# A change to a kernel

A Trainium2 kernel in raw Bass. Each change is traced through the code before it is run; then its result is given, and at the end why.

## The inputs

From the reference program:

~~~python
kernel_name = 'mk_seq_postln_d1_jaxref_r4_7acbf6'
~~~

The reference program's inputs, by name, type and shape:

~~~text
L0_attn_x: float32 [8, 1024, 256]
L0_attn_norm_w: float32 [256]
L0_attn_W_in: float32 [1024, 256]
L0_attn_conv_w: float32 [512, 1, 4]
L0_attn_conv_b: float32 [512]
L0_attn_W_dt: float32 [512, 512]
L0_attn_b_dt: float32 [512]
L0_attn_W_B: float32 [16, 512]
L0_attn_W_C: float32 [16, 512]
L0_attn_A_log: float32 [512, 16]
L0_attn_D_param: float32 [512]
L0_attn_W_out: float32 [256, 512]
L0_attn_residual_scale: float32 []
L0_ffn_w_router: float32 [256, 8]
L0_ffn_w1: float32 [8, 256, 1024]
L0_ffn_b1: float32 [8, 1024]
L0_ffn_w2: float32 [8, 1024, 256]
L0_ffn_b2: float32 [8, 256]
~~~

## The kernel

This version passes the check below. Parts that the changes do not touch are left out, as marked.

~~~python
import numpy as np
import concourse.bass as bass
from concourse import mybir
from contextlib import ExitStack
F32 = mybir.dt.float32
I32 = mybir.dt.int32
U32 = mybir.dt.uint32
ALU = mybir.AluOpType
ACT = mybir.ActivationFunctionType
AX = mybir.AxisListType
B, L, DM, DI, NS = 8, 1024, 256, 512, 16
E, HF, CAP = 8, 1024, 768
T = 20
NB = 52
LP = NB * T
NC = 2 * NB
NQ = 2 * NC
CH = 704
def ok(j):
    return 0 <= j < NB
def ssm_phase(nc, d, YA, X2d, LGd, Bd, Cd):
    ctx = ExitStack()
    with ctx:
        def sb(name, shape, dt=F32):
            return ctx.enter_context(nc.sbuf_tensor(name, shape, dt))
        def sem(name):
            return ctx.enter_context(nc.semaphore(name))
        DA = sb("DA", [128, 4, 8, 4, 16, 11])
        H = sb("H", [128, 3, 4, CH])
        BB = sb("BB", [128, 2, 16, 4, 10])
        CB = sb("CB", [128, 2, 16, 4, 10])
        WIN = sb("WIN", [128, 2, 1024])
        WDT = sb("WDT", [128, 4, 512])
        WBC = sb("WBC", [128, 4, 64])
        WO = sb("WO", [128, 4, 256])
        WR = sb("WR", [128, 2, 8])
        ID = sb("ID", [128, 128])
        MEAN = sb("MEAN", [128, 128])
        CD = sb("CD", [128, 4, 4, 128])
        SM = sb("SM", [128, 96])
        AS = SM[:, 0:64].rearrange("p (a n) -> p a n", a=4)
        CW = SM[:, 64:80].rearrange("p (a k) -> p a k", a=4)
        PV = SM[:, 80:92].rearrange("p (k a) -> p k a", k=3)
        NW = SM[:, 92:94]
        SC = SM[:, 94:96]
        CST = sb("CST", [128, 4])
        XT = sb("XT", [128, 2, 2, 160])
        XN = sb("XN", [128, 2, 2, 160])
        RST = sb("RST", [128, 160])
        XB = sb("XB", [128, 4, 8, 23])
        TA = sb("TA", [128, 4, 8, 20])
        TB = sb("TB", [128, 4, 8, 20])
        XC = sb("XC", [128, 2, 4, 8, 20])
        DX = sb("DX", [128, 2, 4, 8, 21])
        DT = sb("DT", [128, 2, 4, 8, 20])
        SG = sb("SG", [128, 2, 4, 8, 21])
        Z = sb("Z", [128, 4, 8, 20])
        BS = sb("BS", [16, 2, 8, 10])
        CS = sb("CS", [64, 4, 8, 10])
        XR = sb("XR", [80, 2, 256])
        VV = sb("VV", [80, 2, 256])
        BN = sb("BN", [80, 2, 6])
        MVR = sb("MVR", [80, 2, 2])
        NM = sb("NME", [80, 2])
        SD = sb("SD", [80, 2])
        X2T = sb("X2T", [128, 4, 80])
        LGS = sb("LGS", [80, 2, 8])
        SQ = sb("SQ", [128, 4, 64])
        SN = sb("SN", [128, 2, 4])
        HALF = sb("HALF", [128, 4])
        FC = sb("FC", [128, 2, 4])
        CAR = sb("CAR", [128, 4, 64])
        PM = ctx.enter_context(nc.psum_tensor("PM", [128, 2048], F32))
        PAZ = ctx.enter_context(nc.psum_tensor("PAZ", [128, 1024], F32))
        PA, PZ = PAZ[:, 0:512], PAZ[:, 512:1024]
        BOTH = PAZ[:].rearrange("p (m n) -> p m n", m=2)[:, :, 0:320]
        YB = [ctx.enter_context(nc.psum_tensor(f"YB{i}", [128, 512], F32)) for i in range(2)]
# ... lines 78 to 93 left out
        s_nrm, s_ys, s_op, s_tr, s_lg = sem("nrm"), sem("ys"), sem("op"), sem("tr"), sem("lg")
        s_xc, s_u, s_sg, s_m1, s_ca, s_scan, s_red = (
            sem("xc"), sem("u"), sem("sg"), sem("m1"), sem("ca"), sem("scan"), sem("red"))
        s_z, s_v, s_bn, s_mv, s_lgs = sem("z"), sem("v"), sem("bn"), sem("mv"), sem("lgs")
        KD = 0.5 / (0.0495 + 1e-8)
        PRE_C, PRE_CV, PRE_W, N_PRE = 9, 27, 29, 34
# ... lines 100 to 106 left out
        W_ALL = 16 * len(loads)
        def U(c):
            return PM[:, 320 * (c % 2):320 * (c % 2) + 320].rearrange("p (a b t) -> p a b t", a=4, b=8)
        def DBX(u):
            return PM[:, 640 + CH * (u % 2):640 + CH * (u % 2) + CH]
        def YP(q):
            return YB[q % 2][:, 0:160]
        def NP(q):
            return YB[1 - q % 2][:, 256:384]
        def two(j):
            return 32 * (j // 2 + 1)
        def one(j):
            return 16 * (j // 2 + 1)
# ... lines 120 to 137 left out
        def wait_free(eng, users, i, k):
            for n in range(1, 3 * len(users)):
                w, m = i + (k - n) // len(users), (k - n) % len(users)
                ahead, done, value = users[m]
                if ok(w + ahead):
                    eng.wait_ge(done, value(w + ahead))
                    return
        def parts(j):
            lo, hi = max(T * j - 10, 0), min(T * j + 10, L)
            cut = min(hi, (lo // 128 + 1) * 128)
            return [(l, h, l - (T * j - 10)) for l, h in ((lo, cut), (cut, hi)) if h > l]
        def lg_done(j):
            return 16 * 8 * sum(len(parts(k)) for k in range(j))
        def lg_out(eng, j):
            eng.wait_ge(s_lgs, j + 1)
            for g in range(2):
                for b in range(4):
                    for l, h, r in parts(j):
                        eng.dma_start(LGd[l % 128:l % 128 + h - l, 8 * (4 * g + b) + l // 128, :],
                                      LGS[20 * b + r:20 * b + r + h - l, g, :]).then_inc(s_lgd, 16)
        def sync_program(eng):
# ... lines 159 to 161 left out
            for i in range(-4, NB + 3):
                for s in range(16):
# ... lines 164 to 170 left out
                    if u == 0 and 0 <= q + 1 < NQ:
# ... lines 172 to 174 left out
                        if p >= 2:
                            eng.wait_ge(s_m1, 4 * (p - 2) + 4)
                        eng.dma_start(BB[:, p % 2].rearrange("p n b t -> p (n b t)"),
                                      Bd[c, g].rearrange("n e -> (n e)").partition_broadcast(128)
# ... lines 179 to 193 left out
                        for to, done in ((X2d, s_x2d), (YA, s_ya)):
                            for g in range(2):
                                for b in range(4):
                                    r0 = LP * (4 * g + b) + T * j
                                    eng.dma_start(to[r0:r0 + T, :], VV[20 * b:20 * b + 20, g, :]).then_inc(done, 16)
                    if s == 11 and ok(i + 2):
                        j = i + 2
                        q0 = (2 * j) % 4
                        for gg in range(2):
                            eng.wait_ge(s_bcs, 4 * j + 1)
                            eng.dma_start(
                                Bd[2 * j:2 * j + 2, gg].rearrange("c n e -> n c e"),
                                BS[:, :, 4 * gg:4 * gg + 4, :].rearrange("n c b t -> n c (b t)")
                            ).then_inc(s_bd[j % 2], 16)
                            eng.wait_ge(s_bcs, 4 * j + 4)
                            eng.dma_start(
                                Cd[2 * j:2 * j + 2, gg].rearrange("c n e -> n c e"),
                                CS[32:48, q0:q0 + 2, 4 * gg:4 * gg + 4, :].rearrange("n c b t -> n c (b t)")
                            ).then_inc(s_cd[j % 2], 16)
                    if s == 14 and ok(i):
                        if i > 0:
                            eng.wait_ge(s_v, i)
                        for g in range(2):
                            for b in range(4):
                                eng.dma_start(XR[20 * b:20 * b + 20, g, :],
                                              d["xp"][4 * g + b, T * i:T * i + T, :]).then_inc(s_xr, 16)
            eng.wait_ge(s_x2d, 128 * NB)
            eng.wait_ge(s_ya, 128 * NB)
            for n in range(2):
                eng.wait_ge(s_bd[n], two(NB - 2 + n))
                eng.wait_ge(s_cd[n], two(NB - 2 + n))
        def scalar_program(eng):
            for dst, src in loads:
                eng.dma_start(dst, src).then_inc(s_wload, 16)
            eng.wait_ge(s_small, 32)
            eng.activation(AS, AS, ACT.Tanh, scale=0.5 / (5.0 + 1e-8)).then_inc(s_prea, 1)
            eng.wait_ge(s_prea, 1)
            eng.activation(AS, AS, ACT.Exp, scale=10.0).then_inc(s_prea, 1)
            eng.activation(SC[:, 1:2], SC[:, 0:1], ACT.Tanh, scale=0.5).then_inc(s_prea, 1)
            eng.wait_ge(s_pre, PRE_C)
            DUE = [0, 3, 3, 10, 12, 18, 19, 27, 35, 41, 43, 50, 56, 56, 58, 64, 64]
            def exp_a(j, n):
                v = DA[:, (2 * j + n // 2) % 4, 4 * (n % 2):4 * (n % 2) + 4].rearrange(
                    "p b a n t -> p (b a n) t")[:, :, 1:11]
                eng.activation(v, v, ACT.Exp, scale=16.0).then_inc(s_da, 1)
            for i in range(-4, NB + 3):
                for s in range(16):
                    q = 4 * i + s // 4
                    if s % 4 == 0 and 1 <= q <= NQ - 2:
                        eng.wait_ge(s_scan, 4 * q)
                        if q >= 2:
                            eng.wait_ge(s_nrm, q - 1)
                        eng.activation(SQ[:], H[:, (q - 1) % 3].rearrange(
                            "p u (a t) -> p u a t", t=11)[:, :, :, 10], ACT.Square).then_inc(s_hsq, 1)
                    if s == 0 and ok(i + 3):
                        j = i + 3
                        eng.wait_ge(s_xt[j % 2], one(j))
                        if ok(i):
                            eng.wait_ge(s_sg, i + 1)
                        elif ok(i + 1):
                            eng.wait_ge(s_xc, i + 2)
                        eng.activation(TB[:, 0:2].rearrange("p a b t -> p a (b t)"), XT[:, j % 2],
                                       ACT.Square).then_inc(s_sq, 1)
                    if s == 1 and ok(i + 3):
                        j = i + 3
                        eng.wait_ge(s_ssum, j + 1)
                        if ok(i + 2):
                            eng.wait_ge(s_br, 2 * j - 1)
                        if j > 0:
                            eng.wait_ge(s_xn, j)
                        eng.activation(RST[:], PA[:, 320:480], ACT.Copy).then_inc(s_ms, 1)
                    if s == 1 and ok(i + 2):
                        j = i + 2
                        eng.wait_ge(s_br, 2 * j + 2)
                        if j > 0:
                            eng.wait_ge(s_halo, j)
                        eng.activation(XB[:, :, :, 3:23].rearrange("p (m a) b t -> p m (a b) t", m=2),
                                       BOTH.rearrange("p m (n t) -> p m n t", t=20), ACT.Copy).then_inc(s_xb, 1)
                    if s == 5 and ok(i + 2):
                        j = i + 2
                        eng.wait_ge(s_cv, 2 * (j + 1))
                        if ok(i + 3):
                            eng.wait_ge(s_ssum, j + 2)
                        eng.activation(TB[:].rearrange("p (m a) b t -> p m (a b t)", m=2), BOTH, ACT.Tanh).then_inc(s_th, 1)
                    if s in (1, 3, 5) and ok(i):
                        exp_a(i, (s + 1) // 2)
                    if s == 9 and ok(i + 2):
                        j = i + 2
                        if j > 0:
                            eng.wait_ge(s_dt, j)
                        for n, (p, m) in enumerate(((PA, 1), (PZ, 0))):
                            eng.wait_ge(s_dtp, 2 * j + n + 1)
                            for a in range(2):
                                eng.activation(TA[:, 2 * m + a].rearrange("p b t -> p (b t)"),
                                               p[:, 160 * a:160 * a + 160], ACT.Exp,
                                               bias=PV[:, 1, 2 * m + a:2 * m + a + 1]).then_inc(s_ex, 1)
                        pv = PZ[:, 320:480].rearrange("p (b c t) -> p c b t", b=8, c=2)
                        q0 = (2 * j) % 4
                        if j >= 1:
# ... lines 293 to 296 left out
                        eng.activation(CS[32:48, q0:q0 + 2, :, 1:10], pv[32:48, :, :, 0:9],
                                       ACT.Copy).then_inc(s_bcs, 1)
                        eng.activation(CS[32:48, q0 + 1, :, 0:1], pv[32:48, 0, :, 9:10],
                                       ACT.Copy).then_inc(s_bcs, 1)
                        if j >= 1:
                            eng.wait_ge(s_cd[(j - 1) % 2], two(j - 1))
                        eng.activation(CS[32:48, (q0 + 2) % 4, :, 0:1], pv[32:48, 1, :, 9:10],
                                       ACT.Copy).then_inc(s_bcs, 1)
                    if s == 11 and ok(i - 2):
                        j = i - 2
                        eng.wait_ge(s_tr, j + 1)
                        if j > 0:
                            eng.wait_ge(s_lg, j)
                        eng.activation(X2T[:].rearrange("p a b -> p (a b)"), PA[:, 0:320],
                                       ACT.Copy).then_inc(s_x2t, 1)
                    if s == 12:
                        if ok(i + 2):
                            j = i + 2
                            eng.wait_ge(s_min, j + 1)
                            eng.activation(TA[:], TA[:], ACT.Ln, bias=CST[:, 3:4]).then_inc(s_ln, 1)
                        if ok(i + 3):
                            j = i + 3
                            eng.wait_ge(s_ms, j + 1)
                            eng.activation(RST[:], RST[:], ACT.Ln, bias=CST[:, 0:1]).then_inc(s_root, 1)
                        if ok(i + 2):
                            j = i + 2
                            eng.wait_ge(s_ln, j + 1)
                            eng.activation(TA[:], TA[:], ACT.Tanh, bias=CST[:, 2:3], scale=KD).then_inc(s_dth, 1)
                        if ok(i + 3):
                            j = i + 3
                            eng.wait_ge(s_root, j + 1)
                            eng.activation(RST[:], RST[:], ACT.Exp, scale=-0.5).then_inc(s_rs, 1)
                    if s == 14 and ok(i + 1):
                        j = i + 1
                        eng.wait_ge(s_gt, 2 * (j + 1))
                        if ok(i + 2):
                            eng.wait_ge(s_xc, j + 2)
                        eng.activation(TB[:].rearrange("p (m a) b t -> p m (a b t)", m=2), BOTH, ACT.Tanh,
                                       scale=0.5).then_inc(s_tg, 1)
                    if ok(i + 1):
                        j = i + 1
                        c0 = (2 * j) % 4
                        for n in range(DUE[s], DUE[s + 1]):
                            a, m = n // 16, n % 16
                            if n == 0:
                                eng.wait_ge(s_dt, j + 1)
                                if j == 0:
                                    eng.wait_ge(s_pre, N_PRE)
                                if j >= 2:
                                    eng.wait_ge(s_scan, 16 * (j - 1))
                            eng.activation(
                                DA[:, c0:c0 + 2, :, a, m, 1:11].rearrange("p c b t -> p b c t"),
                                DT[:, j % 2, a].rearrange("p b (c t) -> p b c t", c=2), ACT.Tanh,
                                scale=AS[:, a, m:m + 1]).then_inc(s_z64, 1)
                    if s == 15 and ok(i + 1):
                        eng.wait_ge(s_z64, 64 * (i + 2))
                        exp_a(i + 1, 0)
            lg_out(eng, NB - 1)
            eng.wait_ge(s_lgd, lg_done(NB))
        def vector_program(eng):
            eng.memset(MEAN[:], 1.0 / 256).then_inc(s_pre, 1)
            eng.memset(HALF[:], -0.5).then_inc(s_pre, 1)
            for col, val in enumerate((1e-6, 1e-5, -0.0505 * KD, 1.0)):
                eng.memset(CST[:, col:col + 1], val).then_inc(s_pre, 1)
            eng.memset(CS[:], 0.0).then_inc(s_pre, 1)
            eng.memset(XB[:, :, :, 0:3], 0.0).then_inc(s_pre, 1)
            eng.memset(SG[:, 0, :, :, 0:1], 0.0).then_inc(s_pre, 1)
            eng.wait_ge(s_small, 32)
            eng.tensor_scalar(CW, CW, 0.5, None, ALU.mult).then_inc(s_pre, 1)
            eng.tensor_scalar(PV[:, 0, :], PV[:, 0, :], 0.5, None, ALU.mult).then_inc(s_pre, 1)
            eng.wait_ge(s_pre, 11)
            for k in range(4):
                for a in range(4):
                    eng.tensor_scalar(CD[:, k, a], ID[:], CW[:, a, k:k + 1], None, ALU.mult).then_inc(s_pre, 1)
            eng.wait_ge(s_wload, W_ALL)
            for k in range(2):
                eng.tensor_scalar(WIN[:, k], WIN[:, k], NW[:, k:k + 1], None, ALU.mult).then_inc(s_pre, 1)
            eng.memset(DX[:, 0, :, :, 0:1], 0.0).then_inc(s_pre, 1)
            eng.memset(DA[:, :, :, :, :, 0:1].rearrange("p c b a n t -> p (c b a n) t"), 0.0).then_inc(s_pre, 1)
            eng.wait_ge(s_prea, 2)
            eng.tensor_scalar(AS, AS, -0.5 / (8.0 + 1e-8), None, ALU.mult).then_inc(s_pre, 1)
            eng.wait_ge(s_prea, 3)
            eng.tensor_scalar(SC[:, 0:1], SC[:, 1:2], 0.125, 0.125, ALU.mult, ALU.add).then_inc(s_pre, 1)
            eng.wait_ge(s_pre, N_PRE - 1)
            eng.tensor_scalar(WO[:], WO[:], SC[:, 0:1], None, ALU.mult).then_inc(s_pre, 1)
            def vw(t):
                return t.rearrange("p a b t -> p b a t")
            def dt_x(c):
                j, t = c // 2, slice(10 * (c % 2), 10 * (c % 2) + 10)
                eng.wait_ge(s_dt, j + 1)
                eng.wait_ge(s_xc, j + 1)
                if c >= 2:
                    eng.wait_ge(s_m1, 8 * (c - 1))
                eng.tensor_tensor(U(c), DT[:, j % 2, :, :, t], XC[:, j % 2, :, :, t], ALU.mult).then_inc(s_u, 1)
                if c == 0:
                    eng.wait_ge(s_u, 1)
                    eng.memset(U(0).rearrange("p a b t -> p (a b) t")[:, :, 0:9], 0.0).then_inc(s_u, 1)
            def mult(q, u):
                c, g = q // 2, q % 2
                if u == 0:
                    eng.wait_ge(s_bb[q % 2], one(q))
                    eng.wait_ge(s_u, c + 2)
                if 4 * q + u >= 2:
                    eng.wait_ge(s_scan, 4 * q + u - 1)
                eng.tensor_tensor(
                    DBX(u).rearrange("p (a n t) -> p a n t", a=4, n=16)[:, :, :, 1:11],
                    U(c)[:, :, 4 * g + u, :].unsqueeze(2).to_broadcast([128, 4, 16, 10]),
                    BB[:, q % 2, :, u, :].unsqueeze(1).to_broadcast([128, 4, 16, 10]), ALU.mult).then_inc(s_m1, 1)
            def carry(q, u):
                o = PM[:, 640:640 + 2 * CH].rearrange("p (a t) -> p a t", t=11)[:, :, 0]
                if 4 * q + u >= 2:
                    eng.wait_ge(s_scan, 4 * q + u)
                if q < 2:
                    eng.memset(o, 0.0).then_inc(s_ca, 1)
                else:
                    if u == 0:
                        eng.wait_ge(s_car, q - 1)
                    eng.tensor_copy(o, CAR[:, u:u + 2].rearrange("p u a -> p (u a)")).then_inc(s_ca, 1)
            def scan(q, u):
                eng.wait_ge(s_m1, 4 * q + u + 1)
                eng.wait_ge(s_ca, 2 * q + u // 2 + 1)
                if u == 0:
                    eng.wait_ge(s_da, q + 1)
                    if q >= 3:
                        eng.wait_ge(s_ys, 3 * (q - 2))
                a0 = DA[:, (q // 2) % 4, 4 * (q % 2) + u].rearrange("p a n t -> p (a n t)")
                eng.tensor_tensor_scan(H[:, q % 3, u], a0, DBX(u), 0.0, ALU.mult, ALU.add).then_inc(s_scan, 1)
            def norm_sum(q):
                eng.wait_ge(s_nrm, q + 1)
                if q >= 2:
                    eng.wait_ge(s_pow, q - 1)
                eng.tensor_reduce(SN[:, q % 2], NP(q).rearrange("p (u a) -> p u a", u=4), AX.X,
                                  ALU.add).then_inc(s_red, 1)
            def z_out(q):
                c, g = q // 2, q % 2
                j, cc = c // 2, c % 2
                o = vw(Z[:, :, 4 * g:4 * g + 4, 10 * cc:10 * cc + 10])
                yv = YP(q).rearrange("p (u a t) -> p u a t", u=4, a=4)
                eng.wait_ge(s_ys, 3 * (q + 1))
                if q % 4 == 0 and j > 0:
                    eng.wait_ge(s_op, j)
                    eng.wait_ge(s_sgh, j)
                eng.wait_ge(s_sg, j + 1)
                eng.tensor_tensor(o, yv, vw(SG[:, j % 2, :, 4 * g:4 * g + 4, 10 * cc:10 * cc + 10]),
                                  ALU.mult).then_inc(s_z, 1)
            for i in range(-4, NB + 3):
                live = ok(i)
                for s in range(16):
                    r, u = s // 4, s % 4
                    q = 4 * i + r
                    if s == 6 and ok(i + 2):
                        j = i + 2
                        eng.wait_ge(s_th, j + 1)
                        if j >= 2:
                            eng.wait_ge(s_dtp, 2 * (j - 1))
                            eng.wait_ge(s_dx, j - 1)
                        eng.scalar_tensor_tensor(
                            XC[:, j % 2].rearrange("p (m a) b t -> p m (a b t)", m=2),
                            TB[:].rearrange("p (m a) b t -> p m (a b t)", m=2), 1.0, BOTH,
                            ALU.add, ALU.mult).then_inc(s_xc, 1)
                    if live and u % 2 == 0:
                        mult(q, u)
                        carry(q, u)
                        mult(q, u + 1)
                    if u == 2 and 1 <= q <= NQ - 2:
                        norm_sum(q - 1)
                    if s == 2 and live:
                        dt_x(2 * i + 1)
                    if s == 6 and ok(i + 1):
                        dt_x(2 * i + 2)
                    if live:
                        scan(q, u)
                    if u == 0 and 0 <= q - 3 < NQ:
                        z_out(q - 3)
                    if s == 13 and ok(i - 1):
                        j = i - 1
                        eng.wait_ge(s_op, j + 1)
                        eng.wait_ge(s_xr, 128 * (j + 1))
                        if j > 0:
                            eng.wait_ge(s_x2d, 128 * j)
                            eng.wait_ge(s_ya, 128 * j)
                            eng.wait_ge(s_tr, j)
                        eng.scalar_tensor_tensor(
                            VV[:].rearrange("p a b -> p (a b)"), XR[:].rearrange("p a b -> p (a b)"), 2.0,
                            PZ[0:80, :], ALU.mult, ALU.add).then_inc(s_v, 1)
                        eng.wait_ge(s_v, j + 1)
                        for g in range(2):
                            eng.bn_stats(BN[:, g], VV[:, g]).then_inc(s_bn, 1)
                        eng.wait_ge(s_bn, 2 * (j + 1))
                        if j > 0:
                            eng.wait_ge(s_sd, j)
                        for g in range(2):
                            eng.bn_aggr(MVR[:, g], BN[:, g]).then_inc(s_mv, 1)
                    if s == 15 and ok(i + 1):
                        j = i + 1
                        eng.wait_ge(s_tg, j + 1)
                        if j >= 2:
                            eng.wait_ge(s_z, 4 * (j - 1))
                        eng.scalar_tensor_tensor(
                            SG[:, j % 2, :, :, 1:21].rearrange("p (m a) b t -> p m (a b) t", m=2),
                            TB[:].rearrange("p (m a) b t -> p m (a b) t", m=2), 1.0,
                            BOTH.rearrange("p m (n t) -> p m n t", t=20), ALU.add, ALU.mult).then_inc(s_sg, 1)
                    if s == 15 and ok(i - 2):
                        j = i - 2
                        eng.wait_ge(s_lg, j + 1)
                        if j > 0:
                            eng.wait_ge(s_lgd, lg_done(j))
                        eng.tensor_copy(LGS[:].rearrange("p a b -> p (a b)"), PA[0:80, 320:336]).then_inc(s_lgs, 1)
        def gpsimd_program(eng):
            eng.wait_ge(s_pre, PRE_CV)
            for i in range(-4, NB + 3):
                live = ok(i)
                for s in range(16):
                    r, u = s // 4, s % 4
                    q = 4 * i + r
                    if s == 5 and ok(i + 1):
                        j = i + 1
                        if j >= 2:
                            eng.wait_ge(s_ys, 12 * (j - 2) + 10)
                        eng.wait_ge(s_xc, j + 1)
                        eng.tensor_tensor(DX[:, j % 2, :, :, 1:21], XC[:, j % 2],
                                          PV[:, 2, :].unsqueeze(2).unsqueeze(3).to_broadcast([128, 4, 8, 20]),
                                          ALU.mult).then_inc(s_dx, 1)
                        if j > 0:
# ... lines 521 to 525 left out
                    if s == 14 and ok(i - 1):
                        j = i - 1
                        eng.wait_ge(s_mv, 2 * (j + 1))
                        eng.tensor_scalar(NM[:], MVR[:, :, 0], -1.0, 0.0, ALU.mult, ALU.add).then_inc(s_ve, 1)
                        eng.tensor_scalar(SD[:], MVR[:, :, 1], 1.0, 1e-5, ALU.mult, ALU.add).then_inc(s_ve, 1)
                        eng.wait_ge(s_ve, 2 * (j + 1))
                        eng.tensor_tensor(SD[:], SD[:], HALF[0:80, 0:2], ALU.pow).then_inc(s_sd, 1)
                        eng.wait_ge(s_sd, j + 1)
                        for g in range(2):
                            eng.tensor_scalar(VV[:, g], VV[:, g], NM[:, g:g + 1], SD[:, g:g + 1],
                                              ALU.add, ALU.mult).then_inc(s_x2, 1)
                    if s == 10 and ok(i + 2):
                        j = i + 2
                        eng.wait_ge(s_ex, 4 * (j + 1))
                        eng.tensor_scalar(TA[:], TA[:], 1e13, 0.0, ALU.min, ALU.max).then_inc(s_min, 1)
                    if s == 14 and ok(i + 2):
                        j = i + 2
                        eng.wait_ge(s_dth, j + 1)
                        if j >= 2:
                            eng.wait_ge(s_z64, 64 * (j - 1))
                            eng.wait_ge(s_u, 2 * j - 1)
                        eng.tensor_scalar(DT[:, j % 2], TA[:], 0.0495 / 0.5, 0.0505, ALU.mult, ALU.add).then_inc(s_dt, 1)
                    if s == 1 and ok(i) and i > 0:
                        j = i
                        eng.wait_ge(s_sg, j)
                        if j >= 2:
                            eng.wait_ge(s_z, 4 * (j - 1))
                        eng.tensor_copy(SG[:, j % 2, :, :, 0:1], SG[:, 1 - j % 2, :, :, 20:21]).then_inc(s_sgh, 1)
                    if u == 2 and 1 <= q <= NQ - 2:
                        p = q - 1
                        eng.wait_ge(s_red, p + 1)
                        eng.tensor_tensor(FC[:, p % 2], SN[:, p % 2], HALF[:], ALU.pow).then_inc(s_pow, 1)
                        eng.wait_ge(s_pow, p + 1)
                        eng.tensor_scalar(FC[:, p % 2], FC[:, p % 2], 1.25, 1.0, ALU.mult, ALU.min).then_inc(s_fac, 1)
                        eng.wait_ge(s_fac, p + 1)
                        eng.wait_ge(s_ca, 2 * (p + 2))
                        eng.tensor_tensor(CAR[:], H[:, p % 3].rearrange("p u (a t) -> p u a t", t=11)[:, :, :, 10],
                                          FC[:, p % 2].unsqueeze(2).to_broadcast([128, 4, 64]),
                                          ALU.mult).then_inc(s_car, 1)
                    if s == 14 and ok(i + 3):
                        j = i + 3
                        eng.wait_ge(s_rs, j + 1)
                        if j >= 2:
                            eng.wait_ge(s_gt, 2 * (j - 1))
                        eng.tensor_tensor(XN[:, j % 2], XT[:, j % 2], RST[:].unsqueeze(1).to_broadcast([128, 2, 160]),
                                          ALU.mult).then_inc(s_xn, 1)
                    if live:
                        h = H[:, q % 3, u].rearrange("p (a n t) -> p a n t", a=4, n=16)[:, :, :, 0:10]
                        cb = CB[:, q % 2, :, u, :].unsqueeze(1).to_broadcast([128, 4, 16, 10])
                        if u == 0:
                            eng.wait_ge(s_cb[q % 2], one(q))
                        eng.wait_ge(s_scan, 4 * q + u + 1)
                        eng.tensor_tensor(h, h, cb, ALU.mult).then_inc(s_hc, 1)
        def tensor_program(eng):
            def y_sum(q, n0, n1):
                if not 0 <= q < NQ:
                    return
                hv = H[:, q % 3].rearrange("p u (a n t) -> p u a n t", a=4, n=16)
                yv = YP(q).rearrange("p (u a t) -> p u a t", u=4, a=4)
                if n0 == 0:
                    c, g = q // 2, q % 2
                    j, cc = c // 2, c % 2
                    eng.wait_ge(s_dx, j + 1)
                    if j > 0:
                        eng.wait_ge(s_dxh, j)
                    if q >= 2:
                        eng.wait_ge(s_z, q - 1)
                    if 1 <= q < NQ:
                        eng.wait_ge(s_red, min(q, NQ - 2))
                    eng.matmul(yv, ID[:], DX[:, j % 2, :, 4 * g:4 * g + 4, 10 * cc:10 * cc + 10].rearrange(
                        "p a b t -> p b a t"), start=True, stop=False)
                    eng.wait_ge(s_hc, 4 * (q + 1))
                for n in range(n0, n1):
                    mm = eng.matmul(yv, ID[:], hv[:, :, :, n, 0:10], start=False, stop=n == 15)
                mm.then_inc(s_ys, 1)
            def project(j, c0, p):
                for a in range(2):
                    for k in range(2):
                        mm = eng.matmul(p[:, 160 * a:160 * a + 160], WIN[:, k, c0 + 128 * a:c0 + 128 * a + 128],
                                        XN[:, j % 2, k], start=k == 0, stop=k == 1)
                return mm
            def conv(j, m, p):
                eng.matmul(p[:, 0:320].rearrange("p (a n) -> p a n", a=2), ID[:],
                           PV[:, 0, 2 * m:2 * m + 2].unsqueeze(2).to_broadcast([128, 2, 160]), start=True, stop=False)
                for a in range(2):
                    for k in range(4):
                        mm = eng.matmul(p[:, 160 * a:160 * a + 160].rearrange("p (b t) -> p b t", b=8),
                                        CD[:, k, 2 * m + a], XB[:, 2 * m + a, :, k:k + 20],
                                        start=False, stop=a == 1 and k == 3)
                return mm
            def dt_proj(j, m, p):
                for a in range(2):
                    c = 256 * m + 128 * a
                    for k in range(4):
                        mm = eng.matmul(p[:, 160 * a:160 * a + 160], WDT[:, k, c:c + 128],
                                        XC[:, j % 2, k].rearrange("p b t -> p (b t)"), start=k == 0, stop=k == 3)
                return mm
            eng.wait_ge(s_pre, PRE_C)
            for i in range(-4, NB + 3):
                if i == 0:
                    eng.wait_ge(s_pre, N_PRE)
# ... lines 627 to 717 left out
            def _(eng):
                sync_program(eng)
            @block.scalar
            def _(eng):
                scalar_program(eng)
            @block.vector
            def _(eng):
                vector_program(eng)
            @block.gpsimd
            def _(eng):
                gpsimd_program(eng)
            @block.tensor
            def _(eng):
                tensor_program(eng)
def moe_phase(nc, d, YA, X2d, LGd, out):
    ctx = ExitStack()
    with ctx:
        def sb(name, shape, dt=F32):
            return ctx.enter_context(nc.sbuf_tensor(name, shape, dt))
        def sem(name):
            return ctx.enter_context(nc.semaphore("m_" + name))
# ... lines 739 to 742 left out
        XR = sb("XRE", [128, 2, 6, 256])
        XT = sb("XTE", [128, 2, 2, 768])
        HT = sb("HT", [128, 8, 768])
        YS = sb("YS", [128, 3, 2, 256])
        LO = sb("LO", [128, 2, 2, 8, 128])
        HI = sb("HI", [128, 2, 64, 96])
        GT = sb("GT", [128, 2, 48])
        MC = sb("MC", [128, 456])
        ID, TRI, IOL, TK, IO = MC[:, 0:128], MC[:, 128:256], MC[:, 256:384], MC[:, 384:448], MC[:, 448:456]
        ONE = sb("ONE2", [128, 128])
        LG = sb("LG", [128, 64, 8])
        P = sb("P", [128, 64, 8])
        VL = sb("VL", [128, 2, 64, 8])
        OH = sb("OH", [128, 2, 64, 8])
        MM = sb("MM", [128, 8, 64])
        MK = sb("MK", [128, 8, 64])
        CI = sb("CI", [128, 8, 64])
        POS = sb("POS", [128, 64, 8])
        R = sb("R", [128, 3, 64])
        PK, EK, BK, DR, SL, LW, GA = [sb(n, [128, 2, 64]) for n in ("PK", "EK", "BK", "DR", "SL", "LW", "GA")]
        IX = sb("IX", [128, 3, 2, 64], I32)
        IG = sb("IG", [128, 2, 48], I32)
        BN = sb("BN2", [128, 4, 8, 6])
        MV = sb("MV2", [128, 4, 8, 2])
        SD = sb("SD2", [128, 8, 8])
        NM = sb("NM", [128, 8, 8])
        HALF = sb("HALF2", [128, 8])
        PB = [ctx.enter_context(nc.psum_tensor(f"PE{i}", [128, 512], F32)) for i in range(8)]
# ... lines 771 to 782 left out
        RT_P, RT_MM, RT_G, RT_IX = 6, 21, 37, 42
        XRW = X2d
        XF = HI[:].rearrange("p a b c -> p (a b c)").rearrange("p (k j n) -> p k j n", k=6, j=8)
        YF = HT[:].rearrange("p a b -> p (a b)").rearrange("p (k j n) -> p k j n", k=3, j=8)
        YB = YA.rearrange("(b r) n -> b r n", b=B)
        GP = PB[1][:, 0:96]
        IOP = PB[7][:, 0:128]
        def rows(b):
            return XF[:, b] if b < 6 else YF[:, b - 6]
        def bank(n):
            return PB[(2 + n) % 8]
        def evacuated(n):
            if n < 3:
                return s_xtc, n + 1
            e, k = (n - 3) // 22, (n - 3) % 22
            if k < 16:
                return (s_hr, s_hv)[k % 2], 8 * e + k // 2 + 1
            if k < 19:
                return s_xtc, 3 * (e + 1) + k - 15
            return s_ys, 3 * e + k - 18
        def hidden(e, m, h):
            return 3 + 22 * e + 2 * m + h
        def turned(e, c):
            return c if e == 0 else 22 * e - 3 + c
        def result(e, c):
            return 22 * (e + 1) + c
        def shares(b):
            return (6, 7) if b < B - 1 else (4, 6)
# ... lines 811 to 833 left out
            def load_w(e):
                if e >= E:
                    return
                if e >= 2:
                    eng.wait_ge(s_h, 16 * (e - 1))
                eng.dma_start(W1[:, e % 2], d["w1"][e].rearrange("(a p) n -> p a n", p=128)).then_inc(s_wl[e % 2], 16)
                if e >= 2:
                    eng.wait_ge(s_y, 3 * (e - 1))
                eng.dma_start(W2[:, e % 2], d["w2"][e].rearrange("(a p) n -> p a n", p=128)).then_inc(s_wl[e % 2], 16)
# ... lines 843 to 871 left out
        def vector_program(eng):
            def bc(t):
                return t.unsqueeze(2).to_broadcast([128, 64, 8])
# ... lines 875 to 885 left out
            eng.wait_ge(s_ra, 1)
            eng.tensor_reduce(R[:, 1], P[:], AX.X, ALU.add).then_inc(s_rt, 1)
            eng.wait_ge(s_rt, 7)
            eng.reciprocal(R[:, 1], R[:, 1]).then_inc(s_rt, 1)
# ... lines 890 to 892 left out
            for n in range(2):
# ... lines 894 to 899 left out
                eng.wait_ge(s_rt, rt + 2)
                eng.scalar_tensor_tensor(vl, vl, -100.0, iob, ALU.mult, ALU.add).then_inc(s_rt, 1)
                eng.wait_ge(s_rt, rt + 3)
                eng.tensor_reduce(ek, vl, AX.X, ALU.min).then_inc(s_rt, 1)
# ... lines 904 to 906 left out
                if n == 0:
                    eng.wait_ge(s_rt, rt)
                    eng.scalar_tensor_tensor(P[:], OH[:, 0], -4.0, P[:], ALU.mult, ALU.add).then_inc(s_rt, 1)
                    rt += 1
            eng.wait_ge(s_rt, 20)
            eng.tensor_tensor(MM[:].rearrange("p e j -> p j e"), OH[:, 0], OH[:, 1], ALU.add).then_inc(s_rt, 1)
            eng.tensor_tensor(R[:, 2], PK[:, 0], PK[:, 1], ALU.add).then_inc(s_rt, 1)
            eng.wait_ge(s_rt, 22)
            eng.reciprocal(R[:, 2], R[:, 2]).then_inc(s_rt, 1)
            eng.tensor_scalar(BK[:], EK[:], 100.0, 6.0, ALU.add, ALU.mult).then_inc(s_rt, 1)
            eng.wait_ge(s_rt, 23)
            eng.tensor_tensor(GA[:], PK[:], R[:, 2].unsqueeze(1).to_broadcast([128, 2, 64]), ALU.mult).then_inc(s_rt, 1)
            eng.wait_ge(s_rp, 2)
            eng.tensor_tensor_scan(CI[:].rearrange("p e j -> p (e j)"), MK[:].rearrange("p e j -> p (e j)"), PB[1][:], 0.0,
                                   ALU.mult, ALU.add).then_inc(s_rt, 1)
            eng.wait_ge(s_rt, 26)
            eng.tensor_tensor(POS[:], PB[0][:].rearrange("p (e j) -> p j e", e=8),
                              CI[:].rearrange("p e j -> p j e"), ALU.add).then_inc(s_rt, 1)
            eng.wait_ge(s_rt, 27)
            eng.tensor_tensor(VL[:], OH[:], POS[:].unsqueeze(1).to_broadcast([128, 2, 64, 8]), ALU.mult).then_inc(s_rt, 1)
            eng.wait_ge(s_rt, 28)
            eng.tensor_reduce(SL[:], VL[:], AX.X, ALU.add).then_inc(s_rt, 1)
            eng.wait_ge(s_rt, 29)
            eng.tensor_copy(IX[:, 0], SL[:]).then_inc(s_rt, 1)
# ... lines 931 to 934 left out
            eng.wait_ge(s_rt, 31)
            eng.tensor_tensor(BK[:], BK[:], DR[:], ALU.add).then_inc(s_rt, 1)
            eng.wait_ge(s_rt, 32)
            eng.tensor_copy(SL[:], IX[:, 1]).then_inc(s_rt, 1)
            eng.wait_ge(s_rt, 33)
            eng.tensor_copy(LW[:], IX[:, 2]).then_inc(s_rt, 1)
            eng.wait_ge(s_rt, 35)
            eng.tensor_tensor(BK[:], BK[:], SL[:], ALU.add).then_inc(s_rt, 1)
            io48 = IOP[:, 0:48].unsqueeze(1).to_broadcast([128, 8, 48])
            eng.wait_ge(s_iol, 1)
# ... lines 945 to 964 left out
            eng.wait_ge(s_rt, RT_G + 4)
            eng.tensor_tensor(IG[:, 1], IG[:, 1], IG[:, 0], ALU.add).then_inc(s_rt, 1)
            eng.wait_ge(s_bl, 32)
            def turn(e):
                if e >= E:
                    return
                if e >= 2:
                    eng.wait_ge(s_h, 16 * (e - 1))
                for c in range(3):
                    eng.wait_ge(s_xt, 3 * e + c + 1)
                    eng.tensor_copy(XT[:, e % 2, :, 256 * c:256 * c + 256],
                                    bank(turned(e, c))[:].rearrange("p (a n) -> p a n", a=2)).then_inc(s_xtc, 1)
            turn(0)
            for e in range(E):
                for m in range(8):
# ... lines 980 to 982 left out
                    eng.tensor_scalar(HT[:, m, 384:768], bank(hidden(e, m, 1))[:, 0:384], B1[:, e, m:m + 1], 0.0,
                                      ALU.add, ALU.max).then_inc(s_hv, 1)
                turn(e + 1)
                for c in range(3):
# ... lines 987 to 990 left out
                    eng.tensor_tensor(YS[:, i % 3], bank(result(e, c))[:].rearrange("p (h n) -> p h n", h=2),
                                      B2[:, e].unsqueeze(1).to_broadcast([128, 2, 256]), ALU.add).then_inc(s_ys, 1)
            def normed(b):
                eng.wait_ge(s_nm, b + 1)
                for j in range(shares(b)[1], 8):
                    eng.tensor_scalar(rows(b)[:, j], rows(b)[:, j], SD[:, b, j:j + 1], NM[:, b, j:j + 1],
                                      ALU.mult, ALU.add).then_inc(s_x3v, 1)
            for b in range(B):
                x = rows(b)
# ... lines 1000 to 1010 left out
        def gpsimd_program(eng):
# ... lines 1012 to 1022 left out
            def load_e(e):
                if e >= E:
                    return
                if e >= 2:
                    eng.wait_ge(s_xt, 3 * (e - 1))
                for c in range(6):
                    eng.indirect_dma_start(
                        out=XR[:, e % 2, c], out_offset=None, in_=XRW,
                        in_offset=bass.IndirectOffsetOnAxis(ap=IG[:, 0, 6 * e + c:6 * e + c + 1].bitcast(U32), axis=0),
                        bounds_check=B * LP - 1, oob_is_err=False).then_inc(s_xe[e % 2][c // 2], 16)
# ... lines 1033 to 1035 left out
            for e in range(E):
                load_e(e + 2)
                for c in range(3):
                    i = 3 * e + c
                    for h in range(2):
# ... lines 1041 to 1044 left out
                        eng.indirect_dma_start(
                            out=YA, out_offset=bass.IndirectOffsetOnAxis(
                                ap=IG[:, 1, 2 * i + h:2 * i + h + 1].bitcast(U32), axis=0),
                            in_=YS[:, i % 3, h], in_offset=None, bounds_check=B * LP - 1, oob_is_err=False,
                            compute_op=ALU.add).then_inc(s_yo[i % 3], 16)
            for b in range(B):
                x = rows(b)
                eng.wait_ge(s_mv, 8 * (b + 1))
                eng.tensor_scalar(SD[:, b], MV[:, b % 4, :, 1], 1.0, 1e-5, ALU.mult, ALU.add).then_inc(s_va, 1)
                eng.tensor_scalar(NM[:, b], MV[:, b % 4, :, 0], -1.0, 0.0, ALU.mult, ALU.add).then_inc(s_va, 1)
                eng.wait_ge(s_va, 3 * b + 2)
                eng.tensor_tensor(SD[:, b], SD[:, b], HALF[:], ALU.pow).then_inc(s_va, 1)
# ... lines 1057 to 1059 left out
                for j in range(*shares(b)):
                    eng.tensor_scalar(x[:, j], x[:, j], SD[:, b, j:j + 1], NM[:, b, j:j + 1],
                                      ALU.mult, ALU.add).then_inc(s_x3p, 1)
        def tensor_program(eng):
            eng.wait_ge(s_rt, RT_MM)
            eng.wait_ge(s_ld, 16)
            mm = MM[:].rearrange("p e j -> p (e j)")
            eng.matmul(PB[0][:], TRI, mm, start=True, stop=True).then_inc(s_rp, 1)
            eng.matmul(PB[1][:], ONE[:], mm, start=True, stop=True).then_inc(s_rp, 1)
            eng.wait_ge(s_rt, RT_G)
            for c in range(8):
                for n in (1, 0):
                    eng.wait_ge(s_lo, 2 * c + 2 - n)
                    eng.wait_ge(s_gate[n], c + 1)
                    for j in range(8):
                        t = eng.matmul(GP, LO[:, c % 2, n, j], HI[:, n, 8 * c + j], start=(c, n, j) == (0, 1, 0),
                                       stop=(c, n, j) == (7, 0, 7))
                    t.then_inc(s_gi, 1)
            eng.wait_ge(s_rt, RT_IX)
            def turn(e):
                if e >= E:
                    return
                for c in range(3):
                    n = turned(e, c)
                    if n >= 8:
                        eng.wait_ge(*evacuated(n - 8))
                    eng.wait_ge(s_xe[e % 2][c], 32 * (e // 2 + 1))
                    for a in range(2):
                        for h in range(2):
                            t = eng.transpose(bank(n)[:, 256 * a + 128 * h:256 * a + 128 * h + 128],
                                              XR[:, e % 2, 2 * c + h, 128 * a:128 * a + 128], ID)
                    t.then_inc(s_xt, 1)
            turn(0)
            for e in range(E):
                eng.wait_ge(s_wl[e % 2], 32 * (e // 2 + 1))
                eng.wait_ge(s_xtc, 3 * e + 2)
                for m in range(8):
                    for h in range(2):
                        n = hidden(e, m, h)
                        if (m, h) == (0, 1):
                            eng.wait_ge(s_xtc, 3 * e + 3)
                        if n >= 8:
                            eng.wait_ge(*evacuated(n - 8))
                        for a in range(2):
                            t = eng.matmul(bank(n)[:, 0:384], W1[:, e % 2, a, 128 * m:128 * m + 128],
                                           XT[:, e % 2, a, 384 * h:384 * h + 384], start=a == 0, stop=a == 1)
                        t.then_inc(s_h, 1)
                turn(e + 1)
                eng.wait_ge(s_hr, 8 * (e + 1))
                eng.wait_ge(s_hv, 8 * (e + 1))
                for c in range(3):
                    n = result(e, c)
                    eng.wait_ge(*evacuated(n - 8))
                    for h in range(2):
                        for m in range(8):
                            t = eng.matmul(bank(n)[:, 256 * h:256 * h + 256],
                                           HT[:, m, 128 * (2 * c + h):128 * (2 * c + h) + 128], W2[:, e % 2, m, :],
                                           start=m == 0, stop=m == 7)
                    t.then_inc(s_y, 1)
        with nc.Block() as block:
            @block.sync
            def _(eng):
                sync_program(eng)
            @block.scalar
            def _(eng):
                scalar_program(eng)
            @block.vector
            def _(eng):
                vector_program(eng)
            @block.gpsimd
            def _(eng):
                gpsimd_program(eng)
            @block.tensor
            def _(eng):
                tensor_program(eng)
def build(nc, d, out):
    YA = nc.dram_tensor("YA", [B * LP, DM], F32, kind="Internal").ap()
    X2d = nc.dram_tensor("X2d", [B * LP, DM], F32, kind="Internal").ap()
    LGd = nc.dram_tensor("LGd", [128, 8 * B, E], F32, kind="Internal").ap()
    Bd = nc.dram_tensor("Bd", [NC, 2, NS, 40], F32, kind="Internal").ap()
    Cd = nc.dram_tensor("Cd", [NC, 2, NS, 40], F32, kind="Internal").ap()
    ssm_phase(nc, d, YA, X2d, LGd, Bd, Cd)
    moe_phase(nc, d, YA, X2d, LGd, out)
def kernel(**inputs):
# ... lines 1144 to 1174 left out
    for n, v in arrays.items():
        v = np.ascontiguousarray(v)
        feed[f"in_{n}"] = v
        d[n] = nc.dram_tensor(f"in_{n}", v.shape, mybir.dt.from_np(v.dtype), kind="ExternalInput").ap()
    out = nc.dram_tensor("out_y", [B * L, DM], F32, kind="ExternalOutput").ap()
# ... lines 1180 to 1183 left out
~~~

## The check

Each version is built for the chip and then run in the instruction-level simulator with its race detector on. The run must end, and the outputs must be finite and agree with the reference within bounds. A version can fail by a data race, a semaphore race, a deadlock, NaN or inf, wrong values, a read of memory that it has not written, or a refusal by the build. The simulator fills memory that was never written with NaN and refuses most reads of bytes that still belong to an earlier tile. The race detector takes semaphore waits and drains, with what follows from them, as order. Queue order serves between TensorE's matmuls and transposes, except in the row-tile case below; on another engine it does not order a compute instruction's write after an earlier compute instruction's read, whatever the distance. It also counts as data races, when nothing orders them, two engines on one PSUM bank and 32-partition quadrant, reads included; two matmuls from different row tiles of one tiling mode into one bank and quadrant; and two Pool instructions in which different Q7 cores both read or both write the same 16 partitions, the cores being counted from each operand's start partition. A wait on an engine's compute instruction covers its earlier compute instructions. Most reads of SBUF or PSUM bytes last written under another tensor's name are refused, padding included.

## Change 1, to the kernel above

~~~diff
--- before.py
+++ after.py
@@ -240,7 +240,7 @@
                 for s in range(16):
                     q = 4 * i + s // 4
                     if s % 4 == 0 and 1 <= q <= NQ - 2:
-                        eng.wait_ge(s_scan, 4 * q)
+                        eng.wait_ge(s_scan, 2 * q)
                         if q >= 2:
                             eng.wait_ge(s_nrm, q - 1)
                         eng.activation(SQ[:], H[:, (q - 1) % 3].rearrange(
@@ -343,7 +343,7 @@
                                 if j == 0:
                                     eng.wait_ge(s_pre, N_PRE)
                                 if j >= 2:
-                                    eng.wait_ge(s_scan, 16 * (j - 1))
+                                    eng.wait_ge(s_scan, 8 * (j - 1))
                             eng.activation(
                                 DA[:, c0:c0 + 2, :, a, m, 1:11].rearrange("p c b t -> p b c t"),
                                 DT[:, j % 2, a].rearrange("p b (c t) -> p b c t", c=2), ACT.Tanh,
@@ -397,7 +397,7 @@
                     eng.wait_ge(s_bb[q % 2], one(q))
                     eng.wait_ge(s_u, c + 2)
                 if 4 * q + u >= 2:
-                    eng.wait_ge(s_scan, 4 * q + u - 1)
+                    eng.wait_ge(s_scan, (4 * q + u) // 2)
                 eng.tensor_tensor(
                     DBX(u).rearrange("p (a n t) -> p a n t", a=4, n=16)[:, :, :, 1:11],
                     U(c)[:, :, 4 * g + u, :].unsqueeze(2).to_broadcast([128, 4, 16, 10]),
@@ -405,7 +405,7 @@
             def carry(q, u):
                 o = PM[:, 640:640 + 2 * CH].rearrange("p (a t) -> p a t", t=11)[:, :, 0]
                 if 4 * q + u >= 2:
-                    eng.wait_ge(s_scan, 4 * q + u)
+                    eng.wait_ge(s_scan, (4 * q + u) // 2)
                 if q < 2:
                     eng.memset(o, 0.0).then_inc(s_ca, 1)
                 else:
@@ -413,14 +413,15 @@
                         eng.wait_ge(s_car, q - 1)
                     eng.tensor_copy(o, CAR[:, u:u + 2].rearrange("p u a -> p (u a)")).then_inc(s_ca, 1)
             def scan(q, u):
-                eng.wait_ge(s_m1, 4 * q + u + 1)
+                eng.wait_ge(s_m1, 4 * q + u + 2)
                 eng.wait_ge(s_ca, 2 * q + u // 2 + 1)
                 if u == 0:
                     eng.wait_ge(s_da, q + 1)
                     if q >= 3:
                         eng.wait_ge(s_ys, 3 * (q - 2))
-                a0 = DA[:, (q // 2) % 4, 4 * (q % 2) + u].rearrange("p a n t -> p (a n t)")
-                eng.tensor_tensor_scan(H[:, q % 3, u], a0, DBX(u), 0.0, ALU.mult, ALU.add).then_inc(s_scan, 1)
+                a0 = DA[:, (q // 2) % 4, 4 * (q % 2) + u:4 * (q % 2) + u + 2].rearrange("p b a n t -> p (b a n t)")
+                eng.tensor_tensor_scan(H[:, q % 3, u:u + 2].rearrange("p u n -> p (u n)"), a0, PM[:, 640:640 + 2 * CH], 0.0,
+                                       ALU.mult, ALU.add).then_inc(s_scan, 1)
             def norm_sum(q):
                 eng.wait_ge(s_nrm, q + 1)
                 if q >= 2:
@@ -464,10 +465,10 @@
                         dt_x(2 * i + 1)
                     if s == 6 and ok(i + 1):
                         dt_x(2 * i + 2)
-                    if live:
-                        scan(q, u)
                     if u == 0 and 0 <= q - 3 < NQ:
                         z_out(q - 3)
+                    if live and u % 2 == 0:
+                        scan(q, u)
                     if s == 13 and ok(i - 1):
                         j = i - 1
                         eng.wait_ge(s_op, j + 1)
@@ -574,7 +575,7 @@
                         cb = CB[:, q % 2, :, u, :].unsqueeze(1).to_broadcast([128, 4, 16, 10])
                         if u == 0:
                             eng.wait_ge(s_cb[q % 2], one(q))
-                        eng.wait_ge(s_scan, 4 * q + u + 1)
+                        eng.wait_ge(s_scan, 2 * q + u // 2 + 1)
                         eng.tensor_tensor(h, h, cb, ALU.mult).then_inc(s_hc, 1)
         def tensor_program(eng):
             def y_sum(q, n0, n1):
~~~

### Trace

1. The diff, in order.
- Scalar, `SQ` step: `s_scan` wait goes from `4 * q` to `2 * q`; touches H.
- Scalar, tanh into DA: `16 * (j - 1)` becomes `8 * (j - 1)`; touches DA slots.
- `mult`: wait becomes `(4 * q + u) // 2`; touches DBX in PM.
- `carry`: wait becomes `(4 * q + u) // 2`; touches column 0 of each 11-wide row of PM from 640.
- `scan`: `s_m1` wait is one higher; operands now cover two units, 1408 elements of DA, PM[640:2048] and H.
- Vector loop: `z_out` moves ahead of `scan`; `scan` runs only at even u.
- Pool, `h * cb`: wait becomes `2 * q + u // 2 + 1`.

2. Count of `s_scan`. A trip q now has scans at u=0 and u=2, so two increments; q done means 2(q+1).
- `SQ` for q=1 reads H of q-1=0 after 2, which is both scans of q=0. For q=100 it waits for 200, the last scan of q=99. For q=206 it waits for 412, the last scan of q=205.
- DA reuse: j=2 writes slots 0 and 1, last read by q=0..3. Those scans end at 8, and the wait is 8. For j=51 the wait is 400, the end of q=199, which is 4·49+3. Both match.

3. Are the operands of the wide scan contiguous and equal in length? DA is [128,4,8,4,16,11]; two entries of b give 2·704=1408 in one run, and b stops at 8 because 4·1+2+2=8. H[:, q%3, u:u+2] is 2·704. PM[:, 640:2048] is 1408, exactly DBX(0) (640..1343) followed by DBX(1) (1344..2047). For u=2 the b index and H index move to 2..3 while PM stays, which fits `u % 2` in DBX. Only the second input is in PSUM; the Trainium skill (PSUM page) allows one PSUM tensor input to a Vector instruction. The single-unit scan of DBX(0) already crossed from bank 1 to bank 2, so bank crossing is not a new kind of access.

4. Does state leak from unit u into u+1 inside one scan? Each 11-wide row starts with DA column 0, set by `eng.memset(DA[:, :, :, :, :, 0:1]...`, and tanh and `exp_a` write only 1:11. At index 704 the factor is 0, so the state becomes the carry in PM column 0. Row starts inside one unit already reset this way. `carry` writes all 128 column-0 elements, 2·CH/11=128, for both units, and the two mults fill 1:11. All 1408 elements are written before the first read.

5. Do the scan's waits cover both inputs? At (q=0,u=0) the vector order is mult 0, carry, mult 1, scan; `s_m1` ≥ 2 and `s_ca` ≥ 1. At (0,2): `s_m1` ≥ 4, `s_ca` ≥ 2. At (207,2): `s_m1` ≥ 832, `s_ca` ≥ 416. Each count is reached by instructions issued just before, so nothing hangs. `s_da` ≥ q+1 is one `exp_a` per q, covering four b entries, thus both pairs.

6. PM rewritten while a scan reads it? k=4q+u. At (0,2), mult waits for 1: scan(0,0). At (1,0), mult waits for 2, and carry for 2. For odd u, (0,3) waits 3//2=1, the pair before. So both units are written only after the last scan of the other pair. At (0,1) no wait is needed, since nothing has read DBX(1). At (207,2) the wait is 415, and 2·207+1=415 scans were issued. No deadlock and no open write-after-read.

7. H against its readers. Scan(q,0) and (q,2) write slot q%3, last used by q-3. The u=0 wait `s_ys` ≥ 3(q-2) follows y_sum(q-3), which itself waited `s_hc` 4(q-2). The CAR read of H(q-3) is covered because carry(q,0) waits `s_car` ≥ q-1, past p=q-3. `SQ` of q-3 leads through `s_nrm`, `s_red`, `s_pow` and `s_fac` to that same CAR (the `s_nrm` matmul is among the left-out lines, but norm_sum's `s_nrm` wait is printed). Units 0 and 1 are now written together, under the same u=0 waits.

8. Pool's in-place product. At u=0 and u=1 the wait is 2q+1, at u=2 and u=3 it is 2q+2. Scan(q,0) makes 2q+1 and produces both u=0 and u=1. Example q=5: 11, 11, 12, 12. The product writes t 0:10 only; `SQ` and CAR read t=10, so those bytes stay apart. Pool work at u=2 waits `s_ca` ≥ 2(q+1), which carry(q,2) supplies after scan(q,0). No cycle.

9. Can z_out ahead of scan(q,0) deadlock? z_out(q-3) waits `s_ys` 3(q-2), the same value the scan behind it wants. For q-3=4j it also waits `s_op` j, `s_sgh` j and `s_sg` j+1. `s_sgh` j is Pool work at slot 1 of i=j; z_out(4j) is at slot 12, so only earlier scans lie before it. `s_sg` comes from the vector at slot 15 of i=j-1. `s_op` is issued in left-out tensor lines; the printed consumers of q's scans wait for all of q (`s_hc` 4(q+1), `s_scan` 2(q+1)), and the old order already put scan(q,1) behind z_out. The only new postponement is scan(q,0), whose sole partial consumer is Pool's product at slots 12 and 13. No printed work between those products feeds z_out.

10. Ordering that the old odd scans gave by side effect. XC[j%2] at slot 6 overwrites what dt_x(2i+1) read at slot 2 on the same engine; queue order alone does not serve. Slot 2 issues dt_x, then scan(4i,2); slot 4's mult waits `s_scan` ≥ 2(4i+1), that very scan, and so covers dt_x. Closed without scan(4i,3). BN and VV at slot 13 of the next i: scan at slot 14 follows bn_aggr, and slot 0's mult waits for it. At i=NB no mult runs; the VV step waits `s_x2d` 128·j, whose stores follow VV's normalisation, which waited `s_mv` 2j. The left-out sync wait before those stores cannot be seen, but z_out(NQ-3) at i=NB also waits `s_ys`. That chain runs through `s_hc` to Pool's wait for later scans.

11. PSUM banks YB0 and YB1. norm for p writes YB[1-p%2], the bank z_out(p-3) reads. z_out(p-3) sits in trip p, now ahead of scan(p,0); `SQ` for p waits for scan(p,2), so the norm matmul gated by `s_hsq` comes after it. In the other direction, norm_sum(p) in trip p+1 precedes z_out(p-1) in trip p+2. y_sum still waits `s_z` q-1 and `s_red`. The move tightens this order.

12. Semaphore side. `s_scan` is raised by the vector engine only, by scans that each wait on the former through mult and carry, so a wait cannot be met by another increment. Maximum is 416. No printed wait keeps the old scale: `SQ`, tanh, mult, carry and Pool's product are all five, and all were rescaled. The left-out tensor lines 627 to 717 could hold another, but no printed line points to one.

13. Forecast: no fault is found in the printed lines. The riskiest access is the 1408-element scan running from one unit into the next; the zero DA column 0 closes its value, and `s_m1` ≥ 4q+u+2 with `s_ca` closes its inputs. The remaining doubt is a left-out `s_scan` wait. The version should pass.

Verdict before the run: it passes the check (chance of passing: 90 in 100).

### Result

The version passed the check.

## Why change 1 passed

A near version failed with a data race:

~~~text
RaceCondition: Single-core race (core 0)
WRITE(PM) without proper synchronization with prior op READ(PM) which is DVE instruction #43, but this WRITE is only synchronized with DVE instructions through #42.
Prior Instruction I-10199 : DVE TensorScalarPtr wait:S[da]>=1 out=[dt.float32@H_set:[[8448, 128], [1, 1408]]] in=[dt.float32@DA_set:[[22528, 128], [1, 1408]], 0, dt.float32@PM_set+640:[[2048, 128], [1, 1408]]] op0=AluOpType.mult reverse0=False op1=AluOpType.add reverse1=False apply_transpose=False is_tensor_scalar_addr=False is_scalar_tensor_tensor=True is_tensor_tensor_scan=True negate_second_output=False  update:S[scan]++1
[cut]
~~~

From that version to this one:

~~~diff
--- before.py
+++ after.py
@@ -397,4 +397,6 @@
                     eng.wait_ge(s_bb[q % 2], one(q))
                     eng.wait_ge(s_u, c + 2)
+                if 4 * q + u >= 2:
+                    eng.wait_ge(s_scan, (4 * q + u) // 2)
                 eng.tensor_tensor(
                     DBX(u).rearrange("p (a n t) -> p a n t", a=4, n=16)[:, :, :, 1:11],
@@ -403,4 +405,6 @@
             def carry(q, u):
                 o = PM[:, 640:640 + 2 * CH].rearrange("p (a t) -> p a t", t=11)[:, :, 0]
+                if 4 * q + u >= 2:
+                    eng.wait_ge(s_scan, (4 * q + u) // 2)
                 if q < 2:
                     eng.memset(o, 0.0).then_inc(s_ca, 1)
~~~

The paired scan reads all of `PM[:, 640:640 + 2 * CH]`, so no spare half remains. The next pair's `mult` and `carry` write the same bytes from the same engine. The rule that decides is in the check: outside TensorE, queue order does not order a compute instruction's write after an earlier compute instruction's read.

What keeps it right is `eng.wait_ge(s_scan, (4 * q + u) // 2)` in both functions. At (0,2) it asks for 1, which is scan(0,0); at (1,0) for 2; at (207,2) for 415, exactly the scans issued by then. Odd u gives the same value as the even u before it.

The near version lacks both waits. Its message names a WRITE(PM) after the 1408-element read by DVE instruction #43. That scan waits `S[da]>=1`, so it is scan(0,0), and the write was ordered only through #42. The writer is not named; likely it is `mult(0, 2)`, the first write into that range after the scan, with `carry(0, 2)` open in the same way. The two added waits order both.

The rest holds too: DA column 0 is zero, so nothing passes from unit u into u+1, and every printed `s_scan` wait was rescaled to two increments per q.

On a chip. No chip run of this version is shown, and a pass in the simulator leaves that open.

The trace in hindsight. The forecast was right. Step 6 decided it: its values 1, 2 and 415 recount correctly, and the near run fails where those waits are absent.

Step 10 is partly false: "z_out(NQ-3) at i=NB also waits `s_ys`. That chain runs through `s_hc` to Pool's wait for later scans". That chain ends at `s_scan` ≥ 2·205+2 = 412, scan(205,2) in slot 6 of i=51, before the `bn_aggr` in slot 13. `z_out(NQ-1)`, in slot 8 of i=NB, is the one whose chain reaches 416, scan(207,2) in slot 14.

Steps 9, 10, 12 and 13 left doubts on unprinted lines (`s_op`, the store wait, a further `s_scan` wait). The pass settles them for the simulator.

To carry over. When two same-engine steps are merged so that one instruction reads the whole of a formerly alternating buffer, check that every writer of either half comes behind a wait that covers that instruction, or behind a drain, and that every wait on the semaphore follows the new count per trip.
